# A change to a kernel

A Trainium2 kernel in raw Bass. Each change is traced through the code before it is run; then its result is given, and at the end why.

## The inputs

From the reference program:

~~~python
kernel_name = 'mk_decoder_postln_d1_seqx_r4_c090d8'
~~~

The reference program's inputs, by name, type and shape:

~~~text
x: float32 [4, 512, 512]
ctx_2048: float32 [4, 64, 512]
L0_attn_Wq: float32 [512, 512]
L0_attn_Wk: float32 [512, 512]
L0_attn_Wv: float32 [512, 512]
L0_attn_Wo: float32 [512, 512]
L0_xattn_ln_w: float32 [512]
L0_xattn_ln_b: float32 [512]
L0_xattn_wq: float32 [2048, 512]
L0_xattn_wq_scale: float32 []
L0_xattn_q_in_scale: float32 [512]
L0_xattn_wqx: float32 [2048, 512]
L0_xattn_wqx_scale: float32 []
L0_xattn_qx_in_scale: float32 [512]
L0_xattn_wk: float32 [1024, 512]
L0_xattn_wk_scale: float32 []
L0_xattn_k_in_scale: float32 [512]
L0_xattn_wv: float32 [1024, 512]
L0_xattn_wv_scale: float32 []
L0_xattn_v_in_scale: float32 [512]
L0_xattn_w_kv_x: float32 [2048, 512]
L0_xattn_qln_w: float32 [128]
L0_xattn_qln_b: float32 [128]
L0_xattn_kln_w: float32 [128]
L0_xattn_kln_b: float32 [128]
L0_xattn_qxln_w: float32 [128]
L0_xattn_qxln_b: float32 [128]
L0_xattn_kxln_w: float32 [128]
L0_xattn_kxln_b: float32 [128]
L0_xattn_wproj: float32 [512, 4096]
L0_xattn_proj_w_scale: float32 []
L0_xattn_proj_in_scale: float32 []
L0_xattn_proj_smooth: float32 [4096]
L0_ffn_w_gate_up: float32 [4096, 512]
L0_ffn_w_down: float32 [512, 2048]
~~~

## The kernel

This version passes the check below. Parts that the changes do not touch are left out, as marked.

~~~python
from contextlib import ExitStack
import concourse.bass as bass
from concourse import mybir
F32 = mybir.dt.float32
F16 = mybir.dt.float16
BF16 = mybir.dt.bfloat16
U16 = mybir.dt.uint16
ALU = mybir.AluOpType
ACT = mybir.ActivationFunctionType
AX = mybir.AxisListType
RADD = bass.bass_isa.ReduceOp.add
RMAX = bass.bass_isa.ReduceOp.max
P = 128
NB = 4
S = 512
D = 512
KT = D // P
ST = S // P
NG = 8
SC = 64
F = 2048
FT = F // P
EPS = 1e-5
# ... lines 24 to 26 left out
INT_ROUND = 1.5 * 2.0 ** 23
Q, QX, K, V = range(4)
WPART = ((Q,), (QX,), (K, V))
WCOL = {Q: 0, QX: 256, K: 512, V: 640}
WIDE = {Q: 256, QX: 256, K: P, V: P}
WABS = 1024
NABS1, NABS = 2 * F * D // (P * WABS), 3 * F * D // (P * WABS)
NCH = 12
TURN = {(28, 2): 0, (28, 3): 1, (29, 1): 2, (29, 2): 3, (29, 3): 4, (30, 1): 5, (30, 2): 6, (30, 3): 7,
        (31, 0): 8, (31, 1): 9, (31, 2): 10, (31, 3): 11}
KVPART = ((0,), (1, 2), (3,), ())
class Chain:
    def __init__(self, eng, sem):
        self.eng, self.sem, self.base, self.n = eng, sem, 0, 0
    def do(self, ins):
        ins.then_inc(self.sem, 1)
        self.n += 1
    def sync(self):
        self.eng.wait_ge(self.sem, self.base + self.n)
def build(nc, a, out):
    ctx = ExitStack()
    with ctx:
        def sem(name):
            return ctx.enter_context(nc.semaphore(name))
        def sb(stack, name, shape, dt=F32):
            return stack.enter_context(nc.sbuf_tensor(name, shape, dt))
        bank = [ctx.enter_context(nc.psum_tensor(f"bank{i}", [P, 512], F32)) for i in range(8)]
        S0, S1, T0, T1, OB, P0, P1, MB = bank
        SB_, TB_ = [S0, S1], [T0, T1]
# ... lines 56 to 78 left out
        CPOW = cst[:, 4, 0:7]
# ... lines 80 to 82 left out
        wsc = sb(ctx, "wsc", [P, 2])
        winv = sb(ctx, "winv", [P, 2])
# ... lines 85 to 90 left out
        bnA = sb(ctx, "bnA", [P, ST, 6])
        vE = sb(ctx, "vE", [P, ST])
        rstd = sb(ctx, "rstd", [P, ST])
        yb = sb(ctx, "yb", [P, 2, D], BF16)
        terms = sb(ctx, "terms", [P, 4, D], BF16)
        ymag, yck, ysum = terms[:, 0, :], terms[:, 1:3, :], terms[:, 3, :]
        stageAB = ExitStack()
        XQ = sb(stageAB, "XQ", [P, NB, 4, KT, S], BF16)
        stA = ExitStack()
        Wq, Wk, Wv, Wo = (sb(stA, f"W{c}", [P, KT, D]) for c in "qkvo")
        xT = sb(stA, "xT", [P, 2, KT, S])
        qm = sb(stA, "qm", [P, ST, D])
        kA = sb(stA, "kA", [P, ST, D])
# ... lines 104 to 111 left out
        wst = sb(stB, "wst", [P, 2, KT, 256])
        wqs = sb(stB, "wqs", [P, 2, 2, KT, 512], F16)
# ... lines 114 to 121 left out
        KV = sb(stB, "KV", [P, 2, ST, 256])
        kn = sb(stB, "kn", [P, ST, P])
        kxr = sb(stB, "kxr", [P, P])
        VB = sb(stB, "VB", [P, 4, 256])
# ... lines 126 to 139 left out
        wa = sb(stB, "wa", [P, WABS])
# ... lines 141 to 143 left out
        wgu = sb(stC, "wgu", [P, KT, 2 * F], BF16)
        wdn = sb(stC, "wdn", [P, FT, D], BF16)
# ... lines 146 to 165 left out
        names = """small_loaded x_loaded w_loadedq w_loadedk w_loadedv w_loadedo ctx_loaded
# ... lines 167 to 171 left out
            maxA_ready pA_scaled yA_added varA_ready rstdA_ready xn_ready xq_ready
            scores_made proj_q_made proj_kv_made kvx_made av_made pt_made qt_made kt_made kxt_made
            xs_made pxt_made out_made
            max_ready exp_done raw_out kv_out kvx_out qt_out kt_out kxt_out ob_out pt_out pxt_out xexp_done
            bn_ready stats_ready nq_ready pr_scaled xs_sub px_scaled cq_ready acc_done
            wh_ready wl_ready wp_ready vx_cleared vx_copied
            abs_loaded abs_made abs_ready absum_ready tern_scaled tern_int tern_made
            xi_added xi_made xit_made xit_out gu_made silu_done h_made hr_added hb_ready ht_made ht_out dn_made y_ready
            varX_ready varY_ready rstdX_ready rstdY_ready xn_done yo_ready""".split()
        s = {n: sem(n) for n in names}
        chunk_loaded = [sem(f"chunk_loaded{i}") for i in range(2)]
        out_stored = [sem(f"out_stored{i}") for i in range(2)]
        wst_loaded = [sem(f"wst_loaded{i}") for i in range(2)]
        xt_loaded = [sem(f"xt_loaded{i}") for i in range(2)]
        block = ctx.enter_context(nc.Block())
        TT = NB * NG
        def tern(c):
            if c < 8:
                return wgu[:, c // 2, (c % 2) * F:(c % 2 + 1) * F]
            return wdn[:, (c - 8) * 4:(c - 7) * 4, :].rearrange("p k n -> p (k n)")
        def stage(c):
            if c % 2 == 0:
                return wst[:, :, :, :].rearrange("p s k n -> p (s k n)")
            return wqs[:, 0, :, :, :].rearrange("p a k n -> p (a k n)").bitcast(F32)
        def split_weights(g, c, k):
            if c in (K, V):
                lo = WCOL[c] - WCOL[K]
                return whk[:, k, lo:lo + P], wlk[:, k, lo:lo + P]
            lo = WCOL[c]
            return wqs[:, g % 2, 0, k, lo:lo + 256], wqs[:, g % 2, 1, k, lo:lo + 256]
        def staged(part, c, k):
            lo = WCOL[c] - WCOL[WPART[part % 3][0]]
            return wst[:, part % 2, k, lo:lo + WIDE[c]]
        def ktile(ap):
            return ap.rearrange("(k p) n -> p k n", p=P)
        @block.sync
        def _(sp):
            def load_xT(b, slot):
                sp.dma_start(xT[:, slot], a["xT"][b].rearrange("(k p) n -> p k n", p=P)).then_inc(xt_loaded[slot], 16)
            load_xT(0, 0)
            sp.dma_start(Wq[:], ktile(a["Wq"])).then_inc(s["w_loadedq"], 16)
            sp.dma_start(Wk[:], ktile(a["Wk"])).then_inc(s["w_loadedk"], 16)
            sp.dma_start(Wv[:], ktile(a["Wv"])).then_inc(s["w_loadedv"], 16)
            for dst, name in ((lnc[:], "lnc"), (insc[:], "insc"), (hln[:], "hln"), (scal[:], "scal"), (smT[:].rearrange("p g c -> p (g c)"), "smooth")):
                sp.dma_start(dst, a[name]).then_inc(s["small_loaded"], 16)
            sp.dma_start(Wo[:], ktile(a["Wo"])).then_inc(s["w_loadedo"], 16)
            for b in range(NB):
                sp.dma_start(x1[:, b * ST:(b + 1) * ST], a["x"][b].rearrange("(t p) n -> p t n", p=P)).then_inc(s["x_loaded"], 16)
# ... lines 220 to 223 left out
            sp.wait_ge(s["yA_made"], ST * NB)
            sp.dma_start(cT[:], ktile(a["ctxT"])).then_inc(s["ctx_loaded"], 16)
            def load_proj(part):
                if part >= 2:
                    sp.wait_ge(s["wl_ready"], 2 * (part - 1))
                lo = WCOL[WPART[part % 3][0]]
                sp.dma_start(wst[:, part % 2], ktile(a["wcat"][part // 3])[:, :, lo:lo + 256]).then_inc(wst_loaded[part % 2], 16)
            def load_context(g):
                if g:
                    sp.wait_ge(s["kvx_made"], 2 * g)
                sp.dma_start(wkx[:], a["wkvx"][g].rearrange("(k p) n -> p k n", p=P)).then_inc(s["wkx_loaded"], 16)
            def load_out(g):
                if g:
                    sp.wait_ge(s["wp_ready"], g)
                sp.dma_start(wpst[:], a["wproj"][g].rearrange("(k p) n -> p k n", p=P)).then_inc(s["wpst_loaded"], 16)
            def copy_vx(u):
                even, odd = (2 * u) % 4, (2 * u + 1) % 4
                sp.wait_ge(s["kvx_out"], u + 1)
                sp.dma_start(VB[SC:P, even, P:2 * P], VB[0:SC, even, 0:P]).then_inc(s["vx_copied"], 16)
                sp.dma_start(VB[0:SC, odd, 0:P], VB[SC:P, odd, P:2 * P]).then_inc(s["vx_copied"], 16)
            abs1 = a["wgu"].rearrange("(n r) (c w) -> n (r c) w", n=NABS1, w=WABS)
            abs2 = a["wdn"].rearrange("(n q r) w -> n q (r w)", n=NABS - NABS1, q=P)
            def load_abs(n):
                if n:
                    sp.wait_ge(s["abs_made"], n)
                sp.dma_start(wa[:], abs1[n] if n < NABS1 else abs2[n - NABS1]).then_inc(s["abs_loaded"], 16)
            def load_chunk(c):
                if c < 2:
                    sp.wait_ge(s["wl_ready"], 6 * NG)
                    sp.wait_ge(s["proj_q_made"], 4 * (TT - 4))
                else:
                    sp.wait_ge(s["tern_int"], c - 1)
                dst = stage(c)
                if c < 8:
                    src = ktile(a["wgu"])[:, c // 2, (c % 2) * F:(c % 2 + 1) * F]
                else:
                    src = ktile(a["wdn"])[:, (c - 8) * 4:(c - 7) * 4, :]
                    dst = dst.rearrange("p (k n) -> p k n", k=4)
                sp.dma_start(dst, src).then_inc(chunk_loaded[c % 2], 16)
            load_proj(0)
            load_proj(1)
            load_context(0)
            load_proj(2)
            load_out(0)
            copy_vx(0)
# ... lines 269 to 272 left out
            for n in range(TT):
                g, b = n // NB, n % NB
                if b % 2 and n + 1 < TT:
                    copy_vx((n + 1) // 2)
                if b == 0 and g + 1 < NG:
                    load_out(g + 1)
                if b == 1 and g + 1 < NG:
                    load_context(g + 1)
                if n + 1 < NABS:
                    load_abs(n + 1)
                if n == TT - 5:
                    load_chunk(0)
                    load_chunk(1)
                for st in range(ST):
                    if (n, st) in TURN and TURN[n, st] + 2 < NCH:
                        load_chunk(TURN[n, st] + 2)
                if b < 3 and 3 * (g + 1) + b + 2 < 3 * NG:
                    load_proj(3 * (g + 1) + b + 2)
            ov = out.rearrange("b (t p) n -> (b t) p n", p=P)
            sp.wait_ge(s["yo_ready"], 1)
            sp.dma_start(ov[0], yo[:, 0]).then_inc(out_stored[0], 16)
            sp.wait_ge(s["yo_ready"], 2)
# ... lines 295 to 302 left out
        def _(pe):
            mm = nc.tensor.matmul
            def product(dst, lhs, rhs, n=KT):
                for k in range(n):
                    ins = mm(dst, lhs(k), rhs(k), start=(k == 0), stop=(k == n - 1))
                return ins
            def turn_xn(b):
                for k in range(KT):
                    if k == 0:
                        pe.wait_ge(s["xn_ready"], ST * b + ST)
                        pe.wait_ge(s["mA_out"], KT * b + KT)
                    for t in range(ST):
                        ins = nc.tensor.transpose(bank[4 + k][:, t * P:(t + 1) * P], xn[:, t, k * P:(k + 1) * P], identf[:])
                    ins.then_inc(s["xA_turned"], 1)
# ... lines 317 to 352 left out
            turn_xn(NB - 1)
            def project(dst, c, n, j):
                b = n % NB
                for k in range(KT):
                    for m, w in enumerate(split_weights(n // NB, c, k)):
                        ins = mm(dst, XQ[:, b, c, k, j * P:(j + 1) * P], w,
                                 start=(k == 0 and m == 0), stop=(k == KT - 1 and m == 1))
                return ins
            def proj_q(n, j):
                for i, c in enumerate((Q, QX)):
                    if n % NB == 0 and j == 0:
                        pe.wait_ge(s["wl_ready"], 6 * (n // NB) + 2 * (i + 1))
                    ins = project(P0[:, 256 * i:256 * i + 256], c, n, j)
                ins.then_inc(s["proj_q_made"], 1)
# ... lines 367 to 379 left out
            def kvx(u):
                for k in range(KT):
                    ins = mm(P1[:, 0:256], cT[:, k, (u % 2) * P:(u % 2 + 1) * P], wkx[:, k, :], start=(k == 0), stop=(k == KT - 1))
                ins.then_inc(s["kvx_made"], 1)
            def turn_q(n, j):
                pe.wait_ge(s["nq_ready"], 4 * n + j + 1)
                for h in range(4):
                    ins = nc.tensor.transpose(MB[:, h * P:(h + 1) * P], nq[:, j % 2, h * P:(h + 1) * P], identf[:])
                ins.then_inc(s["qt_made"], 1)
            def turn_k(n):
                pe.wait_ge(s["nq_ready"], 4 * n + 3)
                for t in range(ST):
                    ins = nc.tensor.transpose(MB[:, t * P:(t + 1) * P], kn[:, t, :], identf[:])
                ins.then_inc(s["kt_made"], 1)
            def turn_kx(n):
                pe.wait_ge(s["ident_set"], 2)
                pe.wait_ge(s["nq_ready"], 4 * n + 1)
                pe.wait_ge(s["kv_out"], 3 * n + 3)
                nc.tensor.transpose(P1[:, 256:256 + P], kxn[:, :], identf[:]).then_inc(s["kxt_made"], 1)
# ... lines 399 to 412 left out
            def turn_x(t, par):
                pe.wait_ge(s["xi_made"], t + 1)
                if par or not (isinstance(t, int) and t == 0):
                    pe.wait_ge(s["xit_out"], t)
                for k in range(KT):
                    ins = nc.tensor.transpose(MBh[:, k * P:(k + 1) * P], xib[:, k * P:(k + 1) * P], identb[:])
                ins.then_inc(s["xit_made"], 1)
            def project_out(T):
                pe.wait_ge(s["cq_ready"], T + 1)
                for c in range(4):
                    ins = mm(P0[:, :], cq[:, T % 2, c * P:(c + 1) * P], wp[:, c, :], start=(c == 0), stop=(c == 3))
                ins.then_inc(s["out_made"], 1)
# ... lines 425 to 443 left out
            def pair(g, b, first, last):
                n = 4 * g + b
                nxt = not (last and b == 3)
                for st in range(ST):
                    T = 4 * n + st
# ... lines 449 to 464 left out
                    def next_proj():
                        if T >= 3:
                            pe.wait_ge(s["acc_done"], T - 2)
                        if st < 3:
                            proj_kv(n + 1, st)
                        pe.wait_ge(s["raw_out"], 4 * n + 4 + st)
                        proj_q(n + 1, st)
# ... lines 472 to 504 left out
                    if st and T >= 2:
                        if b == 0 and st == 2:
                            pe.wait_ge(s["wp_ready"], g + 1)
                        if T >= 3:
                            pe.wait_ge(s["acc_done"], T - 2)
                        pe.wait_ge(s["raw_out"], 4 * n + 4 + (st + 1 if nxt else 0))
                        project_out(T - 2)
                    if st == 3 and nxt:
# ... lines 513 to 544 left out
            LT = 4 * TT
            def gate_up(t, par, j, first):
                if j == 0:
                    pe.wait_ge(s["xit_out"], t + 1)
                for half in range(2):
                    dst = bank[(2 * j + half) % 4]
                    if j >= 2 or not first:
                        if half == 0:
                            pe.wait_ge(s["silu_done"], 4 * t + (j - 1))
                        else:
                            pe.wait_ge(s["h_made"], 4 * t + (j - 1))
                    col = half * F + j * D
                    for k in range(KT):
                        ins = mm(dst[:], xiT[:, t % 3, k, :], wgu[:, k, col:col + D], start=(k == 0), stop=(k == KT - 1))
                    ins.then_inc(s["gu_made"], 1)
            def turn_h(t, u):
                pe.wait_ge(s["hb_ready"], 4 * t + 2 * u + 2)
                if t:
                    pe.wait_ge(s["ht_out"], 2 * t + (u - 1))
                half = bank[4 + u][:, :].bitcast(BF16)
                for c in range(8):
                    ins = nc.tensor.transpose(half[:, c * P:(c + 1) * P], hb[:, (8 * u + c) * P:(8 * u + c + 1) * P], identb[:])
                ins.then_inc(s["ht_made"], 1)
            def down(t):
                if t:
                    pe.wait_ge(s["y_ready"], t)
                for c in range(FT):
                    if c % 8 == 0:
                        pe.wait_ge(s["ht_out"], 2 * t + c // 8 + 1)
                    ins = mm(bank[6][:], hT[:, c, :], wdn[:, c, :], start=(c == 0), stop=(c == FT - 1))
                ins.then_inc(s["dn_made"], 1)
            NT = NB * ST
            av(LT - 1)
            pe.wait_ge(s["acc_done"], LT - 2)
            project_out(LT - 2)
            turn_x(1, 1)
            pe.wait_ge(s["tern_made"], 8)
            gate_up(0, 0, 0, True)
            gate_up(0, 0, 1, True)
            pe.wait_ge(s["acc_done"], LT - 1)
            project_out(LT - 1)
            gate_up(0, 0, 2, True)
            gate_up(0, 0, 3, True)
            pe.wait_ge(s["tern_made"], 12)
            pe.wait_ge(s["acc_done"], LT)
            pe.wait_ge(s["ob_out"], LT)
            for t in range(NT):
                for j in range(4):
                    if t + 1 < NT:
                        gate_up(t + 1, (t + 1) % 2, j, False)
# ... lines 595 to 600 left out
        def _(act):
            act_f = nc.scalar.activation
            def copy(dst, src):
                return act_f(dst, src, ACT.Copy)
            def x_out(b):
                for k in range(KT):
                    act.wait_ge(s["xA_turned"], KT * b + k + 1)
                    for c in range(4):
                        act_f(XQ[:, b, c, k, :], bank[4 + k][:], ACT.Identity, bias=rowsc[:, 1, c, k:k + 1],
                              scale=rowsc[:, 0, c, k:k + 1]).then_inc(s["xA_out"], 1)
            act.wait_ge(s["rowsc_ready"], 8)
            act.wait_ge(s["small_loaded"], 16 * 5)
            for b in range(NB):
# ... lines 614 to 621 left out
                for e in range(KT):
                    act.wait_ge(s["maxA_ready"], KT * b + e + 1)
                    act_f(pA[:, e, :], bank[4 + e][:], ACT.Exp, bias=mxA[:, e:e + 1], scale=0.25, accum_out=suA[:, e:e + 1]).then_inc(s["pA_exp"], 1)
                for f in range(KT):
                    act.wait_ge(s["vA_made"], KT * b + f + 1)
# ... lines 627 to 631 left out
            def split_high(part, ks):
                act.wait_ge(wst_loaded[part % 2], 16 * (part // 2) + 16)
                for c in WPART[part % 3]:
                    for k in ks:
                        ins = act_f(split_weights(part // 3, c, k)[0], staged(part, c, k), ACT.Copy, scale=srel[:, c, k:k + 1])
                ins.then_inc(s["wh_ready"], 1)
            def rows_proj(g):
                act.wait_ge(s["wpst_loaded"], 16 * g + 16)
                for c in range(4):
                    ins = copy(wp[:, c, :], wpst[:, c, :])
                ins.then_inc(s["wp_ready"], 1)
            def raw_kv(n, j, par):
                act.wait_ge(s["proj_q_made"], 4 * n + j + 1)
                if not (isinstance(n, int) and 4 * n + j == 0):
                    act.wait_ge(s["nq_ready"], 4 * n + j)
                copy(raw[:, :], P0[:, :]).then_inc(s["raw_out"], 1)
                kv_copy(n, j, par)
            def kv_copy(n, part, par):
                if KVPART[part]:
                    act.wait_ge(s["proj_kv_made"], 3 * n + part + 1)
                    lo, hi = KVPART[part][0], KVPART[part][-1] + 1
                    copy(KV[:, par, lo:hi, :].rearrange("p t c -> p (t c)"), P1[:, 0:256 * (hi - lo)]).then_inc(s["kv_out"], 1)
            def kvx_out(u):
                act.wait_ge(s["kvx_made"], u + 1)
                copy(kxr[:, :], P1[:, 0:P])
                for half in range(2):
                    lo = half * SC
                    ins = copy(VB[lo:lo + SC, (2 * u + half) % 4, half * P:(half + 1) * P], P1[lo:lo + SC, P:2 * P])
                ins.then_inc(s["kvx_out"], 1)
            def qt_out(n, j):
                act.wait_ge(s["qt_made"], 4 * n + j + 1)
                for c in range(2):
                    ins = act_f(qT[:, 2 * c:2 * c + 2, j * P:(j + 1) * P], MB[:, c * 256:(c + 1) * 256].rearrange("p (h s) -> p h s", h=2),
                                ACT.Identity, scale=hlq[:, 2 * c:2 * c + 1], bias=hlq[:, 2 * c + 1:2 * c + 2])
                ins.then_inc(s["qt_out"], 1)
            def kt_out(n):
                act.wait_ge(s["kt_made"], n + 1)
                act_f(kT[:, :], MB[:, :], ACT.Identity, scale=hln[:, 2:3], bias=hln[:, 3:4]).then_inc(s["kt_out"], 1)
            def kxt_out(u):
                act.wait_ge(s["kxt_made"], u + 1)
                act_f(kxT[:, :], P1[:, 256:256 + P], ACT.Identity, scale=hln[:, 6:7], bias=hln[:, 7:8]).then_inc(s["kxt_out"], 1)
            act.wait_ge(s["yA_made"], ST * NB)
            act.wait_ge(s["hlq_ready"], 1)
# ... lines 675 to 685 left out
            kxt_out(0)
            act.wait_ge(s["gain_ready"], 1)
            rows_proj(0)
            def sum_abs(n):
                act.wait_ge(s["abs_loaded"], 16 * n + 16)
                act_f(wa[:], wa[:], ACT.Abs, accum_out=asum[:, n:n + 1]).then_inc(s["abs_made"], 1)
            def tern_out(c):
                if c % 4 == 0:
                    act.wait_ge(s["proj_q_made"], 4 * (TT - 3 + c // 4))
                    act.wait_ge(s["proj_kv_made"], 3 * (TT - 3 + c // 4))
                act.wait_ge(s["tern_scaled"], c + 1)
                act_f(tern(c), stage(c), ACT.Copy, bias=-INT_ROUND).then_inc(s["tern_int"], 1)
            def xt_out(t, par):
                act.wait_ge(s["xit_made"], t + 1)
                copy(xiT[:, t % 3, :, :], MBh[:, 0:512].rearrange("p (c s) -> p c s", c=4)).then_inc(s["xit_out"], 1)
            def xi_out(t, par):
                act.wait_ge(s["xi_added"], t + 1)
                if t:
                    act.wait_ge(s["xit_made"], t)
                act_f(xib[:], xi[:], ACT.Copy, bias=-INT_ROUND).then_inc(s["xi_made"], 1)
            def x_norm(t):
                act.wait_ge(s["rstdX_ready"], t + 1)
                act_f(x1[:, t, :], x1[:, t, :], ACT.Identity, scale=rsC[:, 0:1], bias=nbC[:, 0:1]).then_inc(s["xn_done"], 1)
            def ob_out(T):
                act.wait_ge(s["av_made"], T + 1)
                if T >= 2:
                    act.wait_ge(s["cq_ready"], T - 1)
                for c in range(4):
                    ins = act_f(yb[:, T % 2, c * P:(c + 1) * P], OB[:, c * P:(c + 1) * P], ACT.Copy, scale=rsT[:, T // 16, c:c + 1])
                ins.then_inc(s["ob_out"], 1)
            def pair(g, b, first, last):
                n = 4 * g + b
                nxt = not (last and b == 3)
                for st in range(ST):
                    T = 4 * n + st
                    for h in range(2):
                        act.wait_ge(s["max_ready"], 2 * T + h + 1)
                        if T:
                            act.wait_ge(s["pt_made"], 2 * T + (h - 1))
                        act_f(pr[:, h, :], SB_[h][:], ACT.Exp, bias=nmx[:, st, h:h + 1], accum_out=su[:, st, h:h + 1]).then_inc(s["exp_done"], 1)
                    if st == 1:
                        act.wait_ge(s["pxt_made"], n + 1)
                        copy(pxT[:, :, :].rearrange("p t s -> p (t s)"), T0[:, :]).then_inc(s["pxt_out"], 1)
                    if nxt and st in (1, 3):
                        raw_kv(n + 1, st, (b + 1) % 2)
                    if T:
                        ob_out(T - 1)
                    if nxt and st == 3:
                        kt_out(n + 1)
                    if nxt and st == 2:
                        raw_kv(n + 1, st, (b + 1) % 2)
                    for h in range(2):
                        act.wait_ge(s["pt_made"], 2 * T + h + 1)
                        if h == 0 and T >= 2:
                            act.wait_ge(s["av_made"], T - 1)
                        copy(prT[:, st % 2, :, h, :], TB_[h][:].rearrange("p (t s) -> p t s", t=ST)).then_inc(s["pt_out"], 1)
                        if h == 0 and st == 0:
                            qt_out(n, 3)
                        if h == 0 and st in (1, 2) and nxt:
                            qt_out(n + 1, st - 1)
                        if h == 1 and st == 3 and nxt:
                            qt_out(n + 1, 2)
                    if st == 2:
                        if nxt and b % 2:
                            kxt_out((n + 1) // 2)
                        if n < NABS:
                            sum_abs(n)
                    if b == 0 and st == 1 and not first:
                        act.wait_ge(s["out_made"], T - 1)
                        rows_proj(g)
                    if n == TT - 1 and st == 2:
                        xi_out(0, 0)
                    if n == TT - 1 and st == 3:
                        xt_out(0, 0)
                        xi_out(1, 1)
                    if n == TT - 1 and st:
                        x_norm(st - 1)
                    if (n, st) in TURN:
                        tern_out(TURN[n, st])
                    if b < 3 and not last and st in (2, 3):
                        split_high(3 * (g + 1) + b, (0, 1) if st == 2 else (2, 3))
                    if st == 0:
                        if nxt and b % 2:
                            kvx_out((n + 1) // 2)
                        act.wait_ge(s["xs_sub"], n + 1)
                        act_f(px[:, :, :, :], px[:, :, :, :], ACT.Exp).then_inc(s["xexp_done"], 1)
                        if nxt:
                            raw_kv(n + 1, 0, (b + 1) % 2)
# ... lines 774 to 780 left out
            LT = 4 * TT
            ob_out(LT - 1)
            NT = NB * ST
            def silu(t, par, j, first=False):
                act.wait_ge(s["gu_made"], 8 * t + 2 * j + 1)
                if not (first and j < 2):
                    act.wait_ge(s["h_made"], 4 * t + (j - 1))
                act_f(hs[:, j % 2, :], bank[(2 * j) % 4][:], ACT.Silu, scale=am2[:, t % 4, 0:1]).then_inc(s["silu_done"], 1)
            def hb_out(t, j, first):
                act.wait_ge(s["hr_added"], 4 * t + j + 1)
                if j == 0 and not first:
                    act.wait_ge(s["ht_made"], 2 * t)
                act_f(hb[:, j * D:(j + 1) * D], hi_[:, j * D:(j + 1) * D], ACT.Copy, bias=-INT_ROUND).then_inc(s["hb_ready"], 1)
            def h_out(t, u):
                act.wait_ge(s["ht_made"], 2 * t + u + 1)
                if u == 0 and t:
                    act.wait_ge(s["dn_made"], t)
                copy(hT[:, 8 * u:8 * u + 8, :], bank[4 + u][:, :].bitcast(BF16).rearrange("p (c s) -> p c s", c=8)).then_inc(s["ht_out"], 1)
            def y_norm(t, par):
                act.wait_ge(s["rstdY_ready"], t + 1)
                if t >= 2:
                    act.wait_ge(out_stored[par], 16 * (t // 2))
                act_f(yo[:, par], y[:, par], ACT.Identity, scale=rsC[:, 1:2], bias=nbC[:, 1:2]).then_inc(s["yo_ready"], 1)
            xt_out(1, 1)
            xi_out(2, 0)
# ... lines 806 to 826 left out
        def _(dve):
# ... lines 828 to 836 left out
            own.do(v.tensor_scalar(hlq[:, 2:4], hln[:, 4:6], float(P) ** -0.5, None, ALU.mult))
            v.tensor_reduce(smaxp[:], insc[:], AX.X, ALU.max).then_inc(s["insc_max"], 1)
            dve.wait_ge(s["smax_ready"], 1)
            own.do(v.reciprocal(rsmax[:], smax[:]))
# ... lines 841 to 912 left out
            def split_low(part, half):
                dve.wait_ge(s["wh_ready"], 2 * part + half + 1)
                for c in WPART[part % 3]:
                    for k in (2 * half, 2 * half + 1):
                        wh, wl = split_weights(part // 3, c, k)
                        ins = v.scalar_tensor_tensor(out=wl, in0=staged(part, c, k), scalar=srel[:, c, k:k + 1],
                                                     in1=wh, op0=ALU.mult, op1=ALU.subtract)
                ins.then_inc(s["wl_ready"], 1)
            def head_stats(n, j, par):
                dve.wait_ge(s["raw_out"], 4 * n + j + 1)
                for h in range(4):
                    v.bn_stats(bnB[:, h, :], raw[:, h * P:(h + 1) * P])
                slots = list(range(4))
                for i, t in enumerate(KVPART[j]):
                    if i == 0:
                        dve.wait_ge(s["kv_out"], 3 * n + j + 1)
                    v.bn_stats(bnB[:, 4 + i, :], KV[:, par, t, 0:P])
                    slots.append(4 + i)
                if j == 0 and n % 2 == 0:
                    dve.wait_ge(s["kvx_out"], n // 2 + 1)
                    v.bn_stats(bnB[:, 6, :], kxr[:, :])
                    slots.append(6)
                own.do(v.memset(pad[:], 0.0))
                own.sync()
                for h in slots:
                    ins = v.bn_aggr(mvB[:, h, :], bnB[:, h, :])
                ins.then_inc(s["bn_ready"], 1)
            def head_norm(n, j, par):
                dve.wait_ge(s["stats_ready"], 4 * n + j + 1)
                if j == 0 and n % 2 == 0:
                    v.tensor_scalar(kxn[:, :], kxr[:, :], mvB[:, 6, 0:1], rdev[:, 6:7], ALU.subtract, ALU.mult)
                for i, t in enumerate(KVPART[j]):
                    v.tensor_scalar(kn[:, t, :], KV[:, par, t, 0:P], mvB[:, 4 + i, 0:1], rdev[:, 4 + i:5 + i], ALU.subtract, ALU.mult)
                for h in range(4):
                    ins = v.tensor_scalar(nq[:, j % 2, h * P:(h + 1) * P], raw[:, h * P:(h + 1) * P], mvB[:, h, 0:1], rdev[:, h:h + 1],
                                          ALU.subtract, ALU.mult)
                ins.then_inc(s["nq_ready"], 1)
            def scale_rows(T, st):
                for h in range(2):
                    dve.wait_ge(s["exp_done"], 2 * T + h + 1)
                    own.do(v.reciprocal(ri[:, h:h + 1], su[:, st, h:h + 1]))
                    own.sync()
                    v.tensor_scalar(pr[:, h, :], pr[:, h, :], ri[:, h:h + 1], None, ALU.mult).then_inc(s["pr_scaled"], 1)
            def round_terms(T):
                par = T % 2
                dve.wait_ge(s["ob_out"], T + 1)
                own.do(v.tensor_scalar(yb[:, par], yb[:, par], FP8_MAX, -FP8_MAX, ALU.min, ALU.max))
                own.sync()
                own.do(v.tensor_scalar(ymag.bitcast(U16), yb[:, par].bitcast(U16), 0x7F80, None, ALU.bitwise_and))
                own.sync()
                own.do(v.tensor_scalar(yck[:, par], ymag, FP8_TINY, FP8_ROUND, ALU.max, ALU.mult))
                own.sync()
                own.do(v.tensor_tensor(ysum, yb[:, par], yck[:, par], ALU.add))
                own.sync()
                if T >= 2:
                    dve.wait_ge(s["out_made"], T - 1)
                v.tensor_tensor(cq[:, par, :], ysum, yck[:, par], ALU.subtract).then_inc(s["cq_ready"], 1)
            def accumulate(T, slot):
                dve.wait_ge(s["out_made"], T + 1)
                v.scalar_tensor_tensor(out=x1[:, slot, :], in0=P0[:, :], scalar=pscale[:, 0:1], in1=x1[:, slot, :],
                                       op0=ALU.mult, op1=ALU.add).then_inc(s["acc_done"], 1)
            dve.wait_ge(s["yA_made"], ST * NB)
            dve.wait_ge(s["wh_ready"], 1)
# ... lines 976 to 985 left out
            NT = NB * ST
            def stats(src, slot, done):
                own.do(v.bn_stats(bnC[:, slot, :], src))
                own.sync()
                v.memset(padC[:], 0.0)
                v.bn_aggr(mvC[:, slot, :], bnC[:, slot, :]).then_inc(done, 1)
            def scales(t, w):
                own.do(v.tensor_scalar(am[:, w, 1:2], am[:, w, 0:1], EPS, 1.0 / 127.0, ALU.max, ALU.mult))
                own.sync()
                own.do(v.reciprocal(am2[:, t % 4, 2 + w:3 + w], am[:, w, 1:2]))
                own.do(v.tensor_scalar(am2[:, t % 4, w:w + 1], am[:, w, 1:2], wsc[:, w:w + 1], None, ALU.mult))
                own.sync()
            def x_stats(t):
                stats(x1[:, t, :], 0, s["varX_ready"])
            def x_prepare(t, par):
                dve.wait_ge(s["xn_done"], t + 1)
                own.do(v.tensor_reduce(am[:, 0, 0:1], x1[:, t, :], AX.X, ALU.max, apply_absolute_value=True))
                own.sync()
                scales(t, 0)
                if par or not (isinstance(t, int) and t == 0):
                    dve.wait_ge(s["xi_made"], t)
                v.tensor_scalar(xi[:], x1[:, t, :], am2[:, t % 4, 2:3], INT_ROUND, ALU.mult, ALU.add).then_inc(s["xi_added"], 1)
            def tern_scale(c):
                w = 0 if c < 8 else 1
                dve.wait_ge(chunk_loaded[c % 2], 16 * (c // 2 + 1))
                v.tensor_scalar(stage(c), stage(c), winv[:, w:w + 1], INT_ROUND, ALU.mult, ALU.add).then_inc(s["tern_scaled"], 1)
            def tern_clip(c):
                dve.wait_ge(s["tern_int"], c + 1)
                v.tensor_scalar(tern(c), tern(c), 1.0, -1.0, ALU.min, ALU.max).then_inc(s["tern_made"], 1)
            def sums_ready():
                dve.wait_ge(s["abs_made"], NABS)
                v.tensor_reduce(asum2[:, 0:1], asum[:, 0:NABS1], AX.X, ALU.add)
                v.tensor_reduce(asum2[:, 1:2], asum[:, NABS1:NABS], AX.X, ALU.add).then_inc(s["abs_ready"], 1)
            def means_ready():
                dve.wait_ge(s["absum_ready"], 1)
                own.do(v.tensor_scalar(wsc[:, 0:1], asum3[:, 0:1], 1.0 / (2 * F * D), EPS, ALU.mult, ALU.max))
                own.do(v.tensor_scalar(wsc[:, 1:2], asum3[:, 1:2], 1.0 / (F * D), EPS, ALU.mult, ALU.max))
                own.sync()
                own.do(v.reciprocal(winv[:], wsc[:]))
                own.sync()
            def pair(g, b, first, last):
                n = 4 * g + b
                nxt = not (last and b == 3)
                for st in range(ST):
                    T = 4 * n + st
                    if T >= 3 and st != 1:
                        accumulate(T - 3, (4 * b + st - 3) % 16)
                    for h in range(2):
                        dve.wait_ge(s["scores_made"], 2 * T + h + 1)
                        v.tensor_reduce(nmx[:, st, h:h + 1], SB_[h][:], AX.X, ALU.max, negate=True).then_inc(s["max_ready"], 1)
                    if st == 0:
                        head_norm(n, 3, b % 2)
                    elif nxt:
                        head_norm(n + 1, st - 1, (b + 1) % 2)
                    scale_rows(T, st)
                    if nxt and st in (1, 3):
                        head_stats(n + 1, st, (b + 1) % 2)
                    if T:
                        round_terms(T - 1)
                    if nxt and st == 2:
                        head_stats(n + 1, st, (b + 1) % 2)
                    if n == NABS and st == 1:
                        sums_ready()
                    if n == NABS + 1 and st == 1:
                        means_ready()
                    if (n, st) in TURN:
                        c = TURN[n, st]
                        if c:
                            tern_clip(c - 1)
                        tern_scale(c)
                    if n == TT - 1 and st:
                        x_prepare(st - 1, (st - 1) % 2)
                    if n == TT - 1:
                        x_stats(st)
                    if b < 3 and not last and st == 3:
                        split_low(3 * (g + 1) + b, 0)
                    if st == 0:
                        if T >= 2:
                            accumulate(T - 2, (4 * b - 2) % 16)
                        if b and not last:
                            split_low(3 * (g + 1) + b - 1, 1)
                        dve.wait_ge(s["xs_made"], n + 1)
                        xs = MB[:, :].rearrange("p (t h s) -> p t h s", h=2, t=ST)
                        own.do(v.tensor_reduce(xmx[:, :, :], xs, AX.X, ALU.max))
                        own.sync()
                        v.tensor_tensor(px[:].rearrange("p t h s -> p (t h) s"), MB[:, :].rearrange("p (u s) -> p u s", s=SC),
                                        xmx[:].rearrange("p t h -> p (t h)").unsqueeze(2).to_broadcast([P, 2 * ST, SC]),
                                        ALU.subtract).then_inc(s["xs_sub"], 1)
                        dve.wait_ge(s["xexp_done"], n + 1)
                        own.do(v.tensor_reduce(su[:, :, 2:4], px[:, :, :, :], AX.X, ALU.add))
                        own.sync()
                        own.do(v.reciprocal(rix[:], su[:, :, 2:4]))
                        own.sync()
                        v.tensor_tensor(px[:].rearrange("p t h s -> p (t h) s"), px[:].rearrange("p t h s -> p (t h) s"),
                                        rix[:].rearrange("p t h -> p (t h)").unsqueeze(2).to_broadcast([P, 2 * ST, SC]),
                                        ALU.mult).then_inc(s["px_scaled"], 1)
                        if nxt:
                            head_stats(n + 1, 0, (b + 1) % 2)
# ... lines 1084 to 1088 left out
            for b in range(NB):
                pair(NG - 1, b, False, True)
            LT = 4 * TT
            accumulate(LT - 3, 13)
            round_terms(LT - 1)
            accumulate(LT - 2, 14)
            tern_clip(11)
            def h_make(t, par, j):
                dve.wait_ge(s["gu_made"], 8 * t + 2 * j + 2)
                dve.wait_ge(s["silu_done"], 4 * t + j + 1)
                v.scalar_tensor_tensor(out=hh[:, par, j * D:(j + 1) * D], in0=bank[(2 * j + 1) % 4][:], scalar=am2[:, t % 4, 0:1],
                                       in1=hs[:, j % 2, :], op0=ALU.mult, op1=ALU.mult).then_inc(s["h_made"], 1)
            def h_scales(t, par):
                dve.wait_ge(s["h_made"], 4 * t + 4)
                own.do(v.tensor_reduce(am[:, 1, 0:1], hh[:, par, :], AX.X, ALU.max, apply_absolute_value=True))
                own.sync()
                scales(t, 1)
            def h_round(t, par, j, first):
                if not first:
                    dve.wait_ge(s["hb_ready"], 4 * t + (j - 3))
                v.tensor_scalar(hi_[:, j * D:(j + 1) * D], hh[:, par, j * D:(j + 1) * D], am2[:, t % 4, 3:4], INT_ROUND,
                                ALU.mult, ALU.add).then_inc(s["hr_added"], 1)
            def y_make(t, par):
                dve.wait_ge(s["dn_made"], t + 1)
                if t >= 2:
                    dve.wait_ge(s["yo_ready"], t - 1)
                v.scalar_tensor_tensor(out=y[:, par], in0=bank[6][:], scalar=am2[:, t % 4, 1:2], in1=x1[:, t, :],
                                       op0=ALU.mult, op1=ALU.add).then_inc(s["y_ready"], 1)
                dve.wait_ge(s["y_ready"], t + 1)
                if t:
                    dve.wait_ge(s["rstdY_ready"], t)
                stats(y[:, par], 1, s["varY_ready"])
# ... lines 1121 to 1141 left out
        def _(pool):
# ... lines 1143 to 1160 left out
            def deviations(tile):
                pool.wait_ge(s["bn_ready"], tile + 1)
                own.do(g.tensor_tensor(gvar[:], mvB[:, :, 1], geps[:], ALU.add))
                own.sync()
                g.tensor_tensor(rdev[:], gvar[:], CPOW, ALU.pow).then_inc(s["stats_ready"], 1)
            def pair(gr, b, first, last):
                n = 4 * gr + b
                nxt = not (last and b == 3)
                for st in range(ST):
                    T = 4 * n + st
                    if nxt:
                        deviations(4 * n + 4 + st)
                    if n == NABS and st == 1:
                        pool.wait_ge(s["abs_ready"], 1)
                        g.partition_all_reduce(asum3[:], asum2[:], P, RADD).then_inc(s["absum_ready"], 1)
            pool.wait_ge(s["yA_made"], ST * NB)
            g.memset(VB[:], 0.0).then_inc(s["vx_cleared"], 1)
            for j in range(4):
                deviations(j)
# ... lines 1180 to 1196 left out
            def of_x(t):
                deviation(0, s["varX_ready"], t + 1, s["xn_done"], s["rstdX_ready"])
            def of_y(t):
                deviation(1, s["varY_ready"], t + 1, s["yo_ready"], s["rstdY_ready"])
            NT = NB * ST
# ... lines 1202 to 1211 left out
    def cols(x):
        return np.ascontiguousarray(np.asarray(x).reshape(KT, P).T)
# ... lines 1214 to 1218 left out
    def of(x, g, n):
        return x[g * n:(g + 1) * n]
# ... lines 1221 to 1238 left out
def kernel(**inputs):
# ... lines 1240 to 1244 left out
    aps = {k[3:]: nc.dram_tensor(k, v.shape, mybir.dt.from_np(v.dtype), kind="ExternalInput").ap() for k, v in arrays.items()}
    out = nc.dram_tensor("out_rows", (NB, S, D), F32, kind="ExternalOutput").ap()
# ... lines 1247 to 1250 left out
~~~

## The check

Each version is built for the chip and then run in the instruction-level simulator with its race detector on. The run must end, and the outputs must be finite and agree with the reference within bounds. A version can fail by a data race, a semaphore race, a deadlock, NaN or inf, wrong values, a read of memory that it has not written, or a refusal by the build. The simulator fills memory that was never written with NaN and refuses most reads of bytes that still belong to an earlier tile.

## Change 1, to the kernel above

~~~diff
--- before.py
+++ after.py
@@ -31,9 +31,8 @@
 WIDE = {Q: 256, QX: 256, K: P, V: P}
 WABS = 1024
 NABS1, NABS = 2 * F * D // (P * WABS), 3 * F * D // (P * WABS)
-NCH = 12
-TURN = {(28, 2): 0, (28, 3): 1, (29, 1): 2, (29, 2): 3, (29, 3): 4, (30, 1): 5, (30, 2): 6, (30, 3): 7,
-        (31, 0): 8, (31, 1): 9, (31, 2): 10, (31, 3): 11}
+SUMS = {4 * (i // 3) + i % 3 + 1: i for i in range(NABS)}
+TURN = {4 * n + st: i for i, (n, st) in enumerate((n, st) for n in range(10, 28) for st in ((1, 3) if n < 16 else (1,)))}
 KVPART = ((0,), (1, 2), (3,), ())
 class Chain:
     def __init__(self, eng, sem):
@@ -94,6 +93,8 @@
         yb = sb(ctx, "yb", [P, 2, D], BF16)
         terms = sb(ctx, "terms", [P, 4, D], BF16)
         ymag, yck, ysum = terms[:, 0, :], terms[:, 1:3, :], terms[:, 3, :]
+        scr_gu = nc.dram_tensor("tern_gu", (P, KT, 2 * F), BF16, kind="Internal").ap()
+        scr_dn = nc.dram_tensor("tern_dn", (P, FT, D), BF16, kind="Internal").ap()
         stageAB = ExitStack()
         XQ = sb(stageAB, "XQ", [P, NB, 4, KT, S], BF16)
         stA = ExitStack()
@@ -175,24 +176,17 @@
             max_ready exp_done raw_out kv_out kvx_out qt_out kt_out kxt_out ob_out pt_out pxt_out xexp_done
             bn_ready stats_ready nq_ready pr_scaled xs_sub px_scaled cq_ready acc_done
             wh_ready wl_ready wp_ready vx_cleared vx_copied
-            abs_loaded abs_made abs_ready absum_ready tern_scaled tern_int tern_made
+            abs_loaded abs_made abs_ready winv_ready absum_ready tern_read tern_scaled tern_int tern_made tern_stored
             xi_added xi_made xit_made xit_out gu_made silu_done h_made hr_added hb_ready ht_made ht_out dn_made y_ready
             varX_ready varY_ready rstdX_ready rstdY_ready xn_done yo_ready""".split()
         s = {n: sem(n) for n in names}
-        chunk_loaded = [sem(f"chunk_loaded{i}") for i in range(2)]
+        tern_loaded = [sem(f"tern_loaded{i}") for i in range(3)]
         out_stored = [sem(f"out_stored{i}") for i in range(2)]
         wst_loaded = [sem(f"wst_loaded{i}") for i in range(2)]
         xt_loaded = [sem(f"xt_loaded{i}") for i in range(2)]
         block = ctx.enter_context(nc.Block())
         TT = NB * NG
-        def tern(c):
-            if c < 8:
-                return wgu[:, c // 2, (c % 2) * F:(c % 2 + 1) * F]
-            return wdn[:, (c - 8) * 4:(c - 7) * 4, :].rearrange("p k n -> p (k n)")
-        def stage(c):
-            if c % 2 == 0:
-                return wst[:, :, :, :].rearrange("p s k n -> p (s k n)")
-            return wqs[:, 0, :, :, :].rearrange("p a k n -> p (a k n)").bitcast(F32)
+        wt = wa[:, 0:WABS // 2].bitcast(BF16)
         def split_weights(g, c, k):
             if c in (K, V):
                 lo = WCOL[c] - WCOL[K]
@@ -247,19 +241,32 @@
                 if n:
                     sp.wait_ge(s["abs_made"], n)
                 sp.dma_start(wa[:], abs1[n] if n < NABS1 else abs2[n - NABS1]).then_inc(s["abs_loaded"], 16)
-            def load_chunk(c):
-                if c < 2:
-                    sp.wait_ge(s["wl_ready"], 6 * NG)
-                    sp.wait_ge(s["proj_q_made"], 4 * (TT - 4))
+            gu_cols = ktile(a["wgu"])
+            dn_cols = ktile(a["wdn"])
+            def piece(gu, dn, i):
+                if i < NABS1:
+                    return gu[:, i // 4, (i % 4) * WABS:(i % 4 + 1) * WABS]
+                return dn[:, 2 * (i - NABS1):2 * (i - NABS1) + 2, :]
+            def load_tern(i):
+                if i:
+                    sp.wait_ge(s["tern_stored"], 16 * i)
                 else:
-                    sp.wait_ge(s["tern_int"], c - 1)
-                dst = stage(c)
-                if c < 8:
-                    src = ktile(a["wgu"])[:, c // 2, (c % 2) * F:(c % 2 + 1) * F]
+                    sp.wait_ge(s["abs_made"], NABS)
+                dst = wa[:] if i < NABS1 else wa[:].rearrange("p (k n) -> p k n", k=2)
+                sp.dma_start(dst, piece(gu_cols, dn_cols, i)).then_inc(s["tern_read"], 16)
+            def store_tern(i):
+                sp.wait_ge(s["tern_made"], i + 1)
+                src = wt[:] if i < NABS1 else wt[:].rearrange("p (k n) -> p k n", k=2)
+                sp.dma_start(piece(scr_gu, scr_dn, i), src).then_inc(s["tern_stored"], 16)
+            def fetch_tern(i):
+                if i == 0:
+                    sp.wait_ge(s["tern_stored"], 16 * NABS)
+                sp.wait_ge(s["proj_q_made"], 4 * (TT - 3 + i))
+                sp.wait_ge(s["proj_kv_made"], 3 * (TT - 3 + i))
+                if i < 2:
+                    sp.dma_start(wgu[:, 2 * i:2 * i + 2, :], scr_gu[:, 2 * i:2 * i + 2, :]).then_inc(tern_loaded[i], 16)
                 else:
-                    src = ktile(a["wdn"])[:, (c - 8) * 4:(c - 7) * 4, :]
-                    dst = dst.rearrange("p (k n) -> p k n", k=4)
-                sp.dma_start(dst, src).then_inc(chunk_loaded[c % 2], 16)
+                    sp.dma_start(wdn[:], scr_dn).then_inc(tern_loaded[i], 16)
             load_proj(0)
             load_proj(1)
             load_context(0)
@@ -278,14 +285,18 @@
                     load_out(g + 1)
                 if b == 1 and g + 1 < NG:
                     load_context(g + 1)
-                if n + 1 < NABS:
-                    load_abs(n + 1)
-                if n == TT - 5:
-                    load_chunk(0)
-                    load_chunk(1)
-                for st in range(ST):
-                    if (n, st) in TURN and TURN[n, st] + 2 < NCH:
-                        load_chunk(TURN[n, st] + 2)
+                if TT - 4 <= n < TT - 1:
+                    fetch_tern(n - (TT - 4))
+                for T in range(4 * n, 4 * n + 4):
+                    if T in SUMS:
+                        if SUMS[T] + 1 < NABS:
+                            load_abs(SUMS[T] + 1)
+                        else:
+                            load_tern(0)
+                    if T - 1 in TURN:
+                        store_tern(TURN[T - 1])
+                        if TURN[T - 1] + 1 < NABS:
+                            load_tern(TURN[T - 1] + 1)
                 if b < 3 and 3 * (g + 1) + b + 2 < 3 * NG:
                     load_proj(3 * (g + 1) + b + 2)
             ov = out.rearrange("b (t p) n -> (b t) p n", p=P)
@@ -578,14 +589,15 @@
             pe.wait_ge(s["acc_done"], LT - 2)
             project_out(LT - 2)
             turn_x(1, 1)
-            pe.wait_ge(s["tern_made"], 8)
+            pe.wait_ge(tern_loaded[0], 16)
+            pe.wait_ge(tern_loaded[1], 16)
             gate_up(0, 0, 0, True)
             gate_up(0, 0, 1, True)
             pe.wait_ge(s["acc_done"], LT - 1)
             project_out(LT - 1)
             gate_up(0, 0, 2, True)
             gate_up(0, 0, 3, True)
-            pe.wait_ge(s["tern_made"], 12)
+            pe.wait_ge(tern_loaded[2], 16)
             pe.wait_ge(s["acc_done"], LT)
             pe.wait_ge(s["ob_out"], LT)
             for t in range(NT):
@@ -689,12 +701,15 @@
             def sum_abs(n):
                 act.wait_ge(s["abs_loaded"], 16 * n + 16)
                 act_f(wa[:], wa[:], ACT.Abs, accum_out=asum[:, n:n + 1]).then_inc(s["abs_made"], 1)
-            def tern_out(c):
-                if c % 4 == 0:
-                    act.wait_ge(s["proj_q_made"], 4 * (TT - 3 + c // 4))
-                    act.wait_ge(s["proj_kv_made"], 3 * (TT - 3 + c // 4))
-                act.wait_ge(s["tern_scaled"], c + 1)
-                act_f(tern(c), stage(c), ACT.Copy, bias=-INT_ROUND).then_inc(s["tern_int"], 1)
+            def tern_scale(i):
+                w = 0 if i < NABS1 else 1
+                if i == 0:
+                    act.wait_ge(s["winv_ready"], 1)
+                act.wait_ge(s["tern_read"], 16 * i + 16)
+                act_f(wa[:], wa[:], ACT.Copy, scale=winv[:, w:w + 1], bias=INT_ROUND).then_inc(s["tern_scaled"], 1)
+            def tern_round(i):
+                act.wait_ge(s["tern_scaled"], i + 1)
+                act_f(wt[:], wa[:], ACT.Copy, bias=-INT_ROUND).then_inc(s["tern_int"], 1)
             def xt_out(t, par):
                 act.wait_ge(s["xit_made"], t + 1)
                 copy(xiT[:, t % 3, :, :], MBh[:, 0:512].rearrange("p (c s) -> p c s", c=4)).then_inc(s["xit_out"], 1)
@@ -748,8 +763,11 @@
                     if st == 2:
                         if nxt and b % 2:
                             kxt_out((n + 1) // 2)
-                        if n < NABS:
-                            sum_abs(n)
+                    if T in SUMS:
+                        sum_abs(SUMS[T])
+                    if T in TURN:
+                        tern_scale(TURN[T])
+                        tern_round(TURN[T])
                     if b == 0 and st == 1 and not first:
                         act.wait_ge(s["out_made"], T - 1)
                         rows_proj(g)
@@ -760,8 +778,6 @@
                         xi_out(1, 1)
                     if n == TT - 1 and st:
                         x_norm(st - 1)
-                    if (n, st) in TURN:
-                        tern_out(TURN[n, st])
                     if b < 3 and not last and st in (2, 3):
                         split_high(3 * (g + 1) + b, (0, 1) if st == 2 else (2, 3))
                     if st == 0:
@@ -1005,13 +1021,9 @@
                 if par or not (isinstance(t, int) and t == 0):
                     dve.wait_ge(s["xi_made"], t)
                 v.tensor_scalar(xi[:], x1[:, t, :], am2[:, t % 4, 2:3], INT_ROUND, ALU.mult, ALU.add).then_inc(s["xi_added"], 1)
-            def tern_scale(c):
-                w = 0 if c < 8 else 1
-                dve.wait_ge(chunk_loaded[c % 2], 16 * (c // 2 + 1))
-                v.tensor_scalar(stage(c), stage(c), winv[:, w:w + 1], INT_ROUND, ALU.mult, ALU.add).then_inc(s["tern_scaled"], 1)
-            def tern_clip(c):
-                dve.wait_ge(s["tern_int"], c + 1)
-                v.tensor_scalar(tern(c), tern(c), 1.0, -1.0, ALU.min, ALU.max).then_inc(s["tern_made"], 1)
+            def tern_clip(i):
+                dve.wait_ge(s["tern_int"], i + 1)
+                v.tensor_scalar(wt[:], wt[:], 1.0, -1.0, ALU.min, ALU.max).then_inc(s["tern_made"], 1)
             def sums_ready():
                 dve.wait_ge(s["abs_made"], NABS)
                 v.tensor_reduce(asum2[:, 0:1], asum[:, 0:NABS1], AX.X, ALU.add)
@@ -1021,8 +1033,7 @@
                 own.do(v.tensor_scalar(wsc[:, 0:1], asum3[:, 0:1], 1.0 / (2 * F * D), EPS, ALU.mult, ALU.max))
                 own.do(v.tensor_scalar(wsc[:, 1:2], asum3[:, 1:2], 1.0 / (F * D), EPS, ALU.mult, ALU.max))
                 own.sync()
-                own.do(v.reciprocal(winv[:], wsc[:]))
-                own.sync()
+                v.reciprocal(winv[:], wsc[:]).then_inc(s["winv_ready"], 1)
             def pair(g, b, first, last):
                 n = 4 * g + b
                 nxt = not (last and b == 3)
@@ -1044,15 +1055,12 @@
                         round_terms(T - 1)
                     if nxt and st == 2:
                         head_stats(n + 1, st, (b + 1) % 2)
-                    if n == NABS and st == 1:
+                    if n == 8 and st == 1:
                         sums_ready()
-                    if n == NABS + 1 and st == 1:
+                    if n == 9 and st == 1:
                         means_ready()
-                    if (n, st) in TURN:
-                        c = TURN[n, st]
-                        if c:
-                            tern_clip(c - 1)
-                        tern_scale(c)
+                    if T - 1 in TURN:
+                        tern_clip(TURN[T - 1])
                     if n == TT - 1 and st:
                         x_prepare(st - 1, (st - 1) % 2)
                     if n == TT - 1:
@@ -1092,7 +1100,6 @@
             accumulate(LT - 3, 13)
             round_terms(LT - 1)
             accumulate(LT - 2, 14)
-            tern_clip(11)
             def h_make(t, par, j):
                 dve.wait_ge(s["gu_made"], 8 * t + 2 * j + 2)
                 dve.wait_ge(s["silu_done"], 4 * t + j + 1)
@@ -1170,7 +1177,7 @@
                     T = 4 * n + st
                     if nxt:
                         deviations(4 * n + 4 + st)
-                    if n == NABS and st == 1:
+                    if n == 8 and st == 1:
                         pool.wait_ge(s["abs_ready"], 1)
                         g.partition_all_reduce(asum3[:], asum2[:], P, RADD).then_inc(s["absum_ready"], 1)
             pool.wait_ge(s["yA_made"], ST * NB)
~~~

### Trace

1. The diff, hunk by hunk.
 - Constants: `NCH` goes. `SUMS` and a new `TURN` are keyed by T. `TURN` covers n 10..15 at st 1 and 3, then n 16..27 at st 1.
 - Two Internal DRAM tensors, `scr_gu` and `scr_dn`.
 - Semaphores: `winv_ready`, `tern_read`, `tern_stored` and three `tern_loaded` added; `chunk_loaded` dropped. `stage` and `tern` are replaced by `wt`, a BF16 view of the first half of `wa`.
 - SP queue: `load_tern`, `store_tern` and `fetch_tern` replace `load_chunk`. `load_abs` now runs three times per n.
 - PE: the `tern_made` waits become `tern_loaded` waits.
 - ACT: `tern_scale` and `tern_round` replace `tern_out`, and `sum_abs` is keyed by T.
 - DVE: `tern_clip` works on `wt`, `winv` signals `winv_ready`, the n of the sums moves to 8 and 9, and the tail `tern_clip(11)` goes.
 - Pool: the all-reduce moves to n == 8.

2. Counts. NABS1 = 2·2048·512/(128·1024) = 16 and NABS = 24. `SUMS` gives T=1,2,3 → 0,1,2; T=5 → 3; and T=31 → 23, which is 24 entries. `TURN` gives 6·2 + 12 = 24 entries: 41→0, 43→1, 45→2, 47→3, 49→4, 51→5, ..., 61→10, 63→11, 65→12, ..., 109→23. Every piece occurs once, and the pieces at i < 16 tile `wgu` as 4 k-values by 4 column blocks. Pieces 16..23 cover `wdn` two k-values at a time.

3. Do the scratch fetches land on live `XQ` bytes? `fetch_tern(i)` waits `proj_q_made` at 4·(29+i) and `proj_kv_made` at 3·(29+i). Those are the same thresholds the removed `tern_out` used for groups c//4 = 0, 1, 2, covering the same halves of `wgu` and then `wdn`. The first fetch also waits `tern_stored` ≥ 384, which only all 24 stores reach. The page on DMA says the full increment means the data has landed, so the DRAM read is ordered after the writes.

4. Is `wa` reused too early? `load_tern(i)` waits `tern_stored` at 16·i, so only one store is in flight, and it is complete. `load_tern(0)` waits `abs_made` ≥ 24. `tern_round` waits `tern_scaled` i+1, `tern_clip` waits `tern_int` i+1, and `store_tern` waits `tern_made` i+1. The chain over one buffer is closed.

5. Is `tern_round` legal with `wt` overlaying `wa`? Output element e occupies bytes 2e..2e+1 and input element e occupies 4e..4e+3, so an ascending stream overwrites only words already consumed. The engine is ACT, not a two-port VectorE copy. `scale=winv[:, w:w + 1]` has the form that `split_high` uses with `ACT.Copy`, and the immediate bias has the form used in `xi_out`. `winv` is written before `winv_ready`, and ACT waits for it at i = 0.

6. Sums phase against the SP queue. At n=4 (g=1) SP first runs `load_out(2)`, which waits `wp_ready` ≥ 2. That count comes from `rows_proj(1)` on ACT at T=17. Ahead of it at T=17 stands `sum_abs(12)`, which needs load 12. SP issued that load at T=15 (SUMS[15]=11), in iteration n=3, before the wait. ACT passes, runs `rows_proj(1)`, SP goes on, and load 13 at T=17 is ready for ACT at T=18. No cycle forms here, because b=0's first sum always has its load issued in the previous iteration.

7. The same question for the ternary phase: in which SP iteration is each `load_tern` issued? It is issued at `if T - 1 in TURN`, one T after the use. First trips:
 - Piece 0 is loaded at n=7. ACT uses it at T=41.
 - SP at T=42 (n=10) does `store_tern(0)` and `load_tern(1)`, and ACT uses piece 1 at T=43.
 - SP at T=44 (n=11) does `store_tern(1)` and `load_tern(2)`. In iteration 11 that comes after `copy_vx(6)`, which waits `kvx_out` ≥ 7. ACT does `kvx_out(6)` at n=11, st=0, before T=45. Closed.
 - SP at T=46 loads piece 3, used at T=47.

8. The next trip. Piece 3 is used at T=47 (n=11, st=3), so `store_tern(3)` and `load_tern(4)` fall at T=48, which belongs to SP iteration n=12, where g=3 and b=0. Before its T loop that iteration runs `if b == 0 and g + 1 < NG: load_out(g + 1)`, that is `load_out(4)`, whose first line is `sp.wait_ge(s["wp_ready"], g)` with 4.

9. Who raises `wp_ready` to 4? `rows_proj` increments it once per call. `rows_proj(0)` runs before the pairs, then `rows_proj(g)` runs at b=0, st=1 for g = 1, 2, 3. The fourth increment is therefore `rows_proj(3)` on ACT at n=12, st=1, T=49. It cannot come earlier by program order: ACT runs its stream in order, which the PSUM page gives as strict FIFO for ScalarE.

10. What stands before it at T=49 on ACT? The loop body reads `if T in TURN: tern_scale(TURN[T]); tern_round(TURN[T])` and only afterwards `if b == 0 and st == 1 and not first: ... rows_proj(g)`. TURN[49] = 4, so `tern_scale(4)` waits `act.wait_ge(s["tern_read"], 16 * i + 16)`, i.e. 80. By then loads 0..3 have given 64. The fifth comes only from `load_tern(4)`.

11. The cycle: ACT waits at `tern_read` ≥ 80 in `tern_scale(4)`; SP waits at `wp_ready` ≥ 4 in `load_out(4)` and so has not reached `load_tern(4)`; `wp_ready` 4 needs ACT to pass `tern_scale(4)`. Could another call release either side? The printed `load_tern` calls are only the one after `SUMS` ends and the one under `T - 1 in TURN`. No other `rows_proj` call is printed. The unprinted parts of `pair` on PE do not touch these two semaphores, and ACT's pair calls in lines 774 to 780 supply `first`; for g=3 it is false, or `wp` would never be refreshed.

12. Does the removed form explain the change? Before, `load_chunk` ran at n ≥ 27 and ACT's ternary work came after `rows_proj` in the body, so no b=0, st=1 use waited on a load queued behind `load_out` with a pending `wp_ready`. In the new table T=49 is the first use at b=0, st=1. The later ones (T=65, 81, 97) are not reached.

13. Remaining places. The PE `tern_loaded` waits have one DMA each. The `sums_ready`, all-reduce and `means_ready` order at n=8 and n=9 is DVE, Pool, DVE, with the waits intact. The riskiest data paths close in steps 3 to 5. Forecast: SP and ACT stop for ever at n=12, on every schedule, before any output is stored.

Verdict before the run: it deadlocks (chance of passing: 3 in 100).

### Result

The version deadlocked.

~~~text
DeadlockException: Deadlock detected!
simulate(): machine quiescent with 27 timeline(s) still parked — deadlock:
  core 0 I-14404: parked on SemWait { wait: SyncWait { sync_type: semaphore, id: 180, ant_name: Some("tern_read"), wait_mode: sem_ge_imm, wait_value: Some(80), wait_reg: None }, receive_overhead_ns: 8 }
  core 0 I-197: parked on SemWait { wait: SyncWait { sync_type: semaphore, id: 172, ant_name: Some("wp_ready"), wait_mode: sem_ge_imm, wait_value: Some(4), wait_reg: None }, receive_overhead_ns: 0 }
  core 0 I-20306: parked on SemWait { wait: SyncWait { sync_type: semaphore, id: 151, ant_name: Some("exp_done"), wait_mode: sem_ge_imm, wait_value: Some(101), wait_reg: None }, receive_overhead_ns: 7 }
[cut]
~~~

## Trying a fix

Steps 8 to 11 found this fault: the parked waits on `tern_read` at 80 and `wp_ready` at 4 are `tern_scale(4)` on ACT and `load_out(4)` on SP. A repair must let `rows_proj(g)` signal before ACT needs a piece loaded behind `load_out`; reordering ACT also covers T=65.

~~~diff
--- before.py
+++ after.py
@@ -766,10 +766,10 @@
                     if T in SUMS:
                         sum_abs(SUMS[T])
+                    if b == 0 and st == 1 and not first:
+                        act.wait_ge(s["out_made"], T - 1)
+                        rows_proj(g)
                     if T in TURN:
                         tern_scale(TURN[T])
                         tern_round(TURN[T])
-                    if b == 0 and st == 1 and not first:
-                        act.wait_ge(s["out_made"], T - 1)
-                        rows_proj(g)
                     if n == TT - 1 and st == 2:
                         xi_out(0, 0)
~~~

At T=49 `rows_proj(3)` needs only `out_made` 48 and an older `wpst` load, so `wp_ready` reaches 4, SP issues `load_tern(4)`, and ACT gets 80. T=65 closes alike; T=81 and T=97 use pieces loaded one iteration earlier. The `load_proj` waits end at DVE's next st=0, before ACT needs the next piece. The move adds no count or space. The remaining risk is a fault the deadlock hid, in the overlaid `wt` view, the scratch fetches or the left-out PE lines. Chance of passing: 88 in 100.

The patched version passed the check.

The run confirms that the swap cures the hang, though the patched version was not run on a chip. `T=49` and `T=65` are each passed. Loads 4 and 12 are issued only once `rows_proj` has run at those same T, and at `T=81` and `T=97` the ternary work now also follows the `out_made` wait. Placing `load_out` behind the sync loop's T loop is another candidate, which no run tested.

## Why change 1 failed

The rule is from the code: each engine meets its waits in program order, so a load queued behind a wait cannot serve the work that must come before that wait's increment. The PSUM page also calls ScalarE's queue strict FIFO. The earlier kernel was safe because its ternary loads began at n=27, where no `load_out` remains. A chip would hang too: the awaited increments depend on each other.

The trace in hindsight. Steps 8 to 11 decided it. Step 1 is false in "`load_abs` now runs three times per n": n=7 calls it twice (22 and 23, then `load_tern(0)`), and later iterations make no call. Step 11 leaned on left-out lines 774 to 780 for `first`, and on left-out parts of `pair` on PE; the parked sync wait fits that reading. Step 3 took the overlap of `XQ` with the ternary buffers from a layout that is partly left out. The data paths of steps 3 to 5 stand in the patched version, so the simulator accepted them. The later trips of step 12, not reached in the failing version, were run in the patched version.

To carry over. When a load is moved in an in-order queue, find the waits queued ahead of it in the same iteration, and check whether the engine that satisfies them first needs that load; test the trip where the load crosses an iteration boundary.
